# A change to a kernel

A Trainium2 kernel in Tile for eight cores. Each change is traced through the code before it is run; then its result is given, and at the end why.

## The inputs

From the reference program:

~~~python
kernel_name = 'mk_macaron_d2_jaxref_r4_25161d'
~~~

The reference program's inputs, by name, type and shape, before any split over the cores:

~~~text
L0_attn_x: bfloat16 [4, 512, 512]
L0_attn_qkv: bfloat16 [512, 1536]
L0_attn_o_proj: bfloat16 [512, 512]
L0_attn_gamma: bfloat16 [512]
L0_attn_beta: bfloat16 [512]
L0_ffn_W1: bfloat16 [2048, 512]
L0_ffn_W2: bfloat16 [512, 2048]
L0_ffn_W3: bfloat16 [2048, 512]
L1_attn_B: bfloat16 [256, 512]
L1_attn_C: bfloat16 [512, 256]
L1_attn_D: bfloat16 [512]
L1_ffn_gate_w: bfloat16 [1408, 512]
L1_ffn_up_w: bfloat16 [1408, 512]
L1_ffn_down_w: bfloat16 [512, 1408]
L1_ffn_gate_s: bfloat16 [1408]
L1_ffn_up_s: bfloat16 [1408]
L1_ffn_down_s: bfloat16 [512]
~~~

## The kernel

This version passes the check below. Lines that stand in the diff are not repeated here, as marked.

~~~python
import numpy as np
import ml_dtypes
import concourse.bass as bass
from concourse import mybir
from concourse.replica_groups import get_hbm_peer
BF = mybir.dt.bfloat16
F32 = mybir.dt.float32
ALU = mybir.AluOpType
ACT = mybir.ActivationFunctionType
AX = mybir.AxisListType
P = 128
D = 512
EPS = 1e-5
MASKED = -1e30
ALL = ("core_a", "core_b", "hbm")
GROUPS = [list(range(8))]
def input_shard_spec():
    return {
        "L0_attn_x": (("core_a", "core_b"), None, None),
        "L0_ffn_W1": (ALL, None),
        "L0_ffn_W2": (ALL, None),
        "L0_ffn_W3": (ALL, None),
        "L0_attn_o_proj": (None, "hbm"),
        "L1_attn_B": (ALL, None),
        "L1_attn_C": (ALL, None),
        "L1_ffn_gate_w": (ALL, None),
        "L1_ffn_up_w": (ALL, None),
        "L1_ffn_down_w": (ALL, None),
        "L1_ffn_gate_s": (ALL,),
        "L1_ffn_up_s": (ALL,),
        "L1_ffn_down_s": (ALL,),
    }
def _hadamard(n):
    h = np.ones((1, 1), np.float32)
    while h.shape[0] < n:
        h = np.block([[h, h], [h, -h]])
    return h
def _tables():
    ident = np.eye(P, dtype=np.float32)
    had = _hadamard(P)
    had16 = np.kron(np.eye(8, dtype=np.float32), _hadamard(16))
    const = np.concatenate([ident, had, had16], axis=1).astype(ml_dtypes.bfloat16)
    tri = np.where(np.arange(P)[None, :] <= np.arange(P)[:, None], 0.0, MASKED)
    zero = np.zeros((P, P))
    dead = np.full((P, P), MASKED)
    rows = []
    for h in range(2):
        rows.append(
            np.concatenate(
                [tri, zero if h else dead, zero, tri, zero, dead if h else zero], axis=1
            )
        )
    mask = np.concatenate(rows, axis=0).astype(ml_dtypes.bfloat16)
    return const, mask
def kernel(tc, ins, outs):
    nc = tc.nc
    out = outs[0]
    ins = {k: v[tuple(slice(None) for _ in v.shape)] for k, v in ins.items()}
    const_np, mask_np = _tables()
    const_d = nc.inline_tensor(const_np, name="k_const")
    mask_d = nc.inline_tensor(mask_np, name="k_mask")
    import contextlib
    with contextlib.ExitStack() as es:
        wp = es.enter_context(tc.sbuf_pool(name="wp", bufs=1))
        sp = es.enter_context(tc.sbuf_pool(name="sp", bufs=2))
# ... lines 66 to 72 stand in the diff
        nc.scalar.dma_start(out=w3n[:], in_=ins["L0_ffn_W3"].rearrange("(k p) d -> p k d", p=P))
        const = wp.tile([P, 3 * P], BF, name="const")
        nc.sync.dma_start(out=const[:], in_=const_d[:, :])
        ident = const[:, 0:P]
        had = const[:, P : 2 * P]
        had16 = const[:, 2 * P : 3 * P]
        w2n = wp.tile([P, 8, P], BF, name="w2n", tag="w2n")
        nc.sync.dma_start(
            out=w2n[:], in_=ins["L0_ffn_W2"].flatten().rearrange("(j p l) -> p j l", j=8, p=P)
        )
        pid_sc = nc.scalar.partition_id()
        h_sc = nc.scalar.snap(pid_sc % 2)
        x_in = ins["L0_attn_x"]
        xb = [wp.tile([P, D], BF, name=f"xb{t}") for t in range(2)]
        nc.scalar.dma_start(out=xb[0][:], in_=x_in[0, bass.ds(h_sc * P, P), :])
        nc.scalar.dma_start(out=xb[1][:], in_=x_in[0, bass.ds(384 - h_sc * P, P), :])
        half2 = wp.tile([P, 2], F32, name="half2")
        nc.gpsimd.memset(half2[:], -0.5)
        half = half2[:, 0:1]
        srow = wp.tile([16, P], BF, name="srow")
        nc.gpsimd.memset(srow[:], 0.0)
        m13 = [wp.tile([P, 1024], BF, name=f"m13_{k}", tag=f"m13_{k}") for k in range(2)]
        W13 = [wp.tile([P, 8, 2, 4, P], BF, name=f"W13_{k}") for k in range(2)]
        m2 = wp.tile([P, 16, 64], BF, name="m2")
        W2g = wp.tile([P, 8, 16, 64], BF, name="W2g")
        NI = 176
        mgu = wp.tile([P, 8, NI], BF, name="mgu")
        GU = wp.tile([P, 8, 8, NI], BF, name="GU")
        NM = 1472
        mm = wp.tile([P, NM], BF, name="mm")
        MM = wp.tile([P, 8, NM], BF, name="MM")
# ... lines 104 to 325 stand in the diff
        BTc = wp.tile([P, 4, 8, 32], BF, name="BTc", tag="wk")
# ... lines 327 to 393 stand in the diff
                    kvp[t][:], kv[t][:], remote_sem=cc.sems[5 + t], pid=peer.peer_pid,
                    routing_id=peer.peer_routing_id, dma_engine_mask=peer.peer_dma_mask,
# ... lines 396 to 425 stand in the diff
                    )
            sm = sp.tile([P, 4, P], F32, name="sm", tag="tmpf")
            nc.vector.tensor_tensor(
                out=sm[:, 0:nk, :], in0=sps[:, 0:nk, :],
                in1=mk.rearrange("p (a b) -> p a b", b=P), op=ALU.add,
            )
            nm = sp.tile([P, 1], F32, name="nm")
# ... lines 433 to 465 stand in the diff
                    nc.tensor.matmul(
                        pst[:, m, :], lhsT=BTf[:, k, m * P : (m + 1) * P], rhs=zT[:, k, :],
                        start=k == 0, stop=k == 3,
# ... lines 469 to 504 stand in the diff
~~~

## The check

Each version is built for the chip and then run in the instruction-level simulator with its race detector on. The run must end, and the outputs must be finite and agree with the reference within bounds. A version can fail by a data race, a semaphore race, a deadlock, NaN or inf, wrong values, a read of memory that it has not written, or a refusal by the build. The simulator fills memory that was never written with NaN and refuses most reads of bytes that still belong to an earlier tile. Tile gives a tile its slot at its first write; tiles of one tag take their slots in the order in which the code first writes them, while other ready work may be reordered; a deadlock over slots is found when the kernel is built.

## Change 1, to the kernel above

~~~diff
--- before.py
+++ after.py
@@ -66,7 +66,7 @@
         ps = es.enter_context(tc.psum_pool(name="ps", bufs=2))
         def psum(tag, shape, dt=F32):
             return ps.tile(shape, dt, name=f"ps_{tag}", tag=tag)
-        es.enter_context(tc.manual_schedule(engines={mybir.EngineType.Pool}))
+        es.enter_context(tc.manual_schedule())
         w1n = wp.tile([P, 2, D], BF, name="w1n", tag="w1n")
         nc.sync.dma_start(out=w1n[:], in_=ins["L0_ffn_W1"].rearrange("(k p) d -> p k d", p=P))
         w3n = wp.tile([P, 2, D], BF, name="w3n", tag="w3n")
@@ -104,222 +104,247 @@
         kvp = [wp.tile([P, 8, P], BF, name=f"kvp{t}") for t in range(2)]
         oall = [wp.tile([P, 8, D], BF, name=f"oall{t}") for t in range(2)]
         shared = [W13[0][:], W13[1][:], W2g[:], GU[:], MM[:]] + [w[:] for w in kvp + oall]
-        cc = es.enter_context(tc.collective(replica_groups=GROUPS, shared_outs=shared, sems=11))
+        cc = es.enter_context(tc.collective(replica_groups=GROUPS, shared_outs=shared, sems=12))
         flat = "R p f -> S p R f"
         def gather(i, dst, src, acq):
             inc = cc.remote_dma_broadcast_einops(dst, src, remote_sem=cc.sems[i], repeat=flat)
             cc.wait_inc(cc.sems[i], inc, acquire=[acq])
-        for hk in range(2):
-            pt = psum("tp", [P, 8, P], BF)
-            for w, src in enumerate((w1n, w3n)):
-                for dk in range(4):
-                    nc.tensor.transpose(
-                        pt[:, w * 4 + dk, :], src[:, hk, dk * P : (dk + 1) * P], ident
-                    )
-            nc.vector.tensor_copy(m13[hk][:, 0:512], pt[:, 0:4, :].rearrange("p a b -> p (a b)"))
-            nc.scalar.copy(m13[hk][:, 512:1024], pt[:, 4:8, :].rearrange("p a b -> p (a b)"))
-        gather(0, W13[0][:].rearrange("p r a b c -> p r (a b c)"), m13[0][:], W13[0][:])
-        def later(shape, name, tag=None):
-            w = wp.tile(shape, BF, name=name, tag=tag or name)
-            nc.gpsimd.memset(w[0:1, 0:1] if len(shape) == 2 else w[0:1, 0:1, 0:1], 0.0)
-            return w
-        def on_sync():
-            p = nc.sync.partition_id()
-            return nc.sync.snap(p % 2), nc.sync.snap(p // 2)
-        h_sp, dk_sp = on_sync()
         qkv = ins["L0_attn_qkv"]
-        wqv = later([P, 3 * D], "wqv")
+        wo = wp.tile([P, 4, 256], BF, name="wo")
+        nc.sync.dma_start(out=wo[:], in_=ins["L0_attn_o_proj"].rearrange("(k p) n -> p k n", p=P))
+        pid_sp = nc.sync.partition_id()
+        h_sp, dk_sp = nc.sync.snap(pid_sp % 2), nc.sync.snap(pid_sp // 2)
+        wqv = wp.tile([P, 3 * D], BF, name="wqv")
         nc.sync.dma_start(out=wqv[:], in_=qkv[bass.ds(dk_sp * P, P), :])
-        wk = later([P, 2, D], "wk")
+        wk = wp.tile([P, 2, D], BF, name="wk", tag="wk")
         nc.sync.dma_start(
             out=wk[:], in_=qkv[bass.ds(h_sp * 256, 256), D : 2 * D].rearrange("(k p) n -> p k n", p=P)
         )
-        wo = later([P, 4, 256], "wo")
-        nc.sync.dma_start(out=wo[:], in_=ins["L0_attn_o_proj"].rearrange("(k p) n -> p k n", p=P))
-        dnn = later([64, 1408], "dnn")
+        dnn = wp.tile([64, 1408], BF, name="dnn")
         nc.sync.dma_start(out=dnn[:], in_=ins["L1_ffn_down_w"][:, :])
-        bn_ = later([32, D], "bn_")
+        bn_ = wp.tile([32, D], BF, name="bn_")
         nc.sync.dma_start(out=bn_[:], in_=ins["L1_attn_B"][:, :])
-        cn_ = later([64, 256], "cn_")
+        cn_ = wp.tile([64, 256], BF, name="cn_")
         nc.sync.dma_start(out=cn_[:], in_=ins["L1_attn_C"][:, :])
         nc.sync.dma_start(out=srow[0:4, :], in_=ins["L0_attn_gamma"].rearrange("(k p) -> k p", p=P))
         nc.sync.dma_start(out=srow[4:8, :], in_=ins["L0_attn_beta"].rearrange("(k p) -> k p", p=P))
         nc.sync.dma_start(out=srow[12:13, 0:64], in_=ins["L1_ffn_down_s"].unsqueeze(0))
-        gun = later([P, 4, D], "gun")
         for w, nm in enumerate(("gate", "up")):
             ss = ins[f"L1_ffn_{nm}_s"].unsqueeze(0)
             nc.sync.dma_start(out=srow[8 + 2 * w : 9 + 2 * w, :], in_=ss[:, 0:P])
             nc.sync.dma_start(out=srow[9 + 2 * w : 10 + 2 * w, 0:48], in_=ss[:, P:NI])
-            src = ins[f"L1_ffn_{nm}_w"]
-            nc.sync.dma_start(out=gun[:, 2 * w, :], in_=src[0:P, :])
-            nc.sync.dma_start(out=gun[0:48, 2 * w + 1, :], in_=src[P:NI, :])
+        gun = wp.tile([P, 4, D], BF, name="gun")
         mask = wp.tile([P, 768], BF, name="mask")
-        nc.sync.dma_start(out=mask[:], in_=mask_d[bass.ds(h_sp * P, P), :])
         dvec = wp.tile([P, D], BF, name="dvec")
-        nc.sync.dma_start(out=dvec[:], in_=ins["L1_attn_D"].partition_broadcast(P))
-        gather(1, W13[1][:].rearrange("p r a b c -> p r (a b c)"), m13[1][:], W13[1][:])
-        def ln_stats(x):
-            st = sp.tile([P, 6], F32, name="st")
-            nc.vector.bn_stats(out=st[:], in_=x)
+        def late_loads():
+            for w in (gun[0:1, 0:1, 0:1], mask[0:1, 0:1], dvec[0:1, 0:1]):
+                nc.gpsimd.memset(w, 0.0)
+            nc.sync.dma_start(out=mask[:], in_=mask_d[bass.ds(h_sp * P, P), :])
+            for w, nm in enumerate(("gate", "up")):
+                src = ins[f"L1_ffn_{nm}_w"]
+                nc.sync.dma_start(out=gun[:, 2 * w, :], in_=src[0:P, :])
+                nc.sync.dma_start(out=gun[0:48, 2 * w + 1, :], in_=src[P:NI, :])
+            nc.sync.dma_start(out=dvec[:], in_=ins["L1_attn_D"].partition_broadcast(P))
+        def ln_start(x, attn=False, split=True):
+            st = sp.tile([P, 2, 6], F32, name="st")
+            for i in range(2):
+                nc.vector.bn_stats(out=st[:, i, :], in_=x[:, i * 256 : (i + 1) * 256])
             mv = sp.tile([P, 2], F32, name="mv")
             nc.vector.bn_aggr(out=mv[:], in_=st[:])
-            ve = sp.tile([P, 1], F32, name="ve")
+            ve = sp.tile([P, 2], F32, name="ve")
+            n = 1
+            if attn:
+                nc.vector.tensor_scalar(
+                    out=ve[:, 0:1], in0=mv[:, 1:2], scalar1=1.0 + EPS, scalar2=EPS * EPS, op0=ALU.mult, op1=ALU.add
+                )
+                n = 2
             nc.vector.tensor_scalar(
-                out=ve[:], in0=mv[:, 1:2], scalar1=EPS, scalar2=None, op0=ALU.add
-            )
-            r = sp.tile([P, 1], F32, name="r")
-            nc.gpsimd.tensor_tensor(out=r[:], in0=ve[:], in1=half, op=ALU.pow)
+                out=ve[:, n - 1 : n], in0=mv[:, 1:2], scalar1=EPS, scalar2=None, op0=ALU.add
+            )
+            r = sp.tile([P, 2], F32, name="r")
+            nc.gpsimd.tensor_tensor(out=r[:, 0:n], in0=ve[:, 0:n], in1=half2[:, 0:n], op=ALU.pow)
             return mv, r
         def normalize(x, mv, r):
             z = sp.tile([P, D], BF, name="z")
             nc.vector.tensor_scalar(
-                out=z[:], in0=x, scalar1=mv[:, 0:1], scalar2=r[:], op0=ALU.subtract, op1=ALU.mult
+                out=z[:], in0=x, scalar1=mv[:, 0:1], scalar2=r[:, 0:1], op0=ALU.subtract, op1=ALU.mult
             )
             return z
-        def transpose(z, dst, gb=None):
+        def transpose(z):
             pt = psum("tp", [P, 4, P], BF)
             for k in range(4):
                 nc.tensor.transpose(pt[:, k, :], z[:, k * P : (k + 1) * P], ident)
-            if gb is None:
-                nc.vector.tensor_copy(dst[:, 0:4, :], pt[:])
-            else:
-                for k in range(4):
-                    nc.vector.tensor_scalar(
-                        out=dst[:, k, :], in0=pt[:, k, :], scalar1=gb[0][:, k : k + 1],
-                        scalar2=gb[1][:, k : k + 1], op0=ALU.mult, op1=ALU.add,
-                    )
-        def ln_T(x, nm):
-            mv, r = ln_stats(x)
+            return pt
+        def ln_T(x, t, first=False):
+            yield 0, 0, 0
+            mv, r = ln_start(x)
+            yield 0, 0.9, 0
             z = normalize(x, mv, r)
-            zT = sp.tile([P, 4, P], BF, name=f"zT{nm}")
-            transpose(z, zT)
+            yield 0.3, 0.6, 0
+            pt = transpose(z)
+            zT = sp.tile([P, 4, P], BF, name=f"zT{t}")
+            nc.vector.tensor_copy(zT[:], pt[:])
             return z, zT
-        def up(zT, nchunk, lhs, t):
+        def up(zT, nchunk, lhs, t, nb=(0, 0)):
             hid = wp.tile([P, 16, P], BF, name=f"hid{t}", tag=f"hid{t}")
             c0 = 0
+            lat = 0.6
             while c0 < nchunk:
                 n = min(4, nchunk - c0)
                 g = psum("g", [P, 4, P])
                 u = psum("u", [P, 4, P])
+                s = sp.tile([P, 4, P], BF, name="s")
                 for w, dst in enumerate((g, u)):
+                    yield n * 0.265, lat, nb[c0 // 8]
+                    lat = 0
                     for j in range(n):
                         for k in range(4):
                             nc.tensor.matmul(
                                 dst[:, j, :], lhsT=lhs(c0 + j, w, k), rhs=zT[:, k, :],
                                 start=k == 0, stop=k == 3,
                             )
-                s = sp.tile([P, 4, P], BF, name="s")
-                nc.scalar.activation(s[:, 0:n, :], g[:, 0:n, :], ACT.Silu)
+                    if w == 0:
+                        nc.scalar.activation(s[:, 0:n, :], g[:, 0:n, :], ACT.Silu)
                 nc.vector.tensor_tensor(
                     out=hid[:, c0 : c0 + n, :], in0=s[:, 0:n, :], in1=u[:, 0:n, :], op=ALU.mult
                 )
                 c0 += n
             return hid
-        def down(hid, nchunk, rhs):
-            acc = psum("acc", [P, D])
-            for c in range(nchunk):
+        def ffn(x, zT, which, stage, t, nb=(0, 0, 0), last=False):
+            n = 16 if which == 0 else 11
+            lhs, rhs = (lhs0, rhs0) if which == 0 else (lhs1, rhs1)
+            hid = yield from up(zT, n, lhs, t, nb)
+            y = sp.tile([P, D], BF if last else F32, name=f"x{stage}_{t}", tag=f"xl{t}" if last else f"x{t}")
+            for h in range(2):
+                cols = slice(h * 256, (h + 1) * 256)
+                acc = psum("acc", [P, 256])
+                for c0 in range(0, n, 8):
+                    m = min(8, n - c0)
+                    yield m * 0.132, 0, nb[2]
+                    for c in range(c0, c0 + m):
+                        nc.tensor.matmul(
+                            acc[:], lhsT=hid[:, c, :], rhs=rhs(c, h), start=c == 0, stop=c == n - 1
+                        )
+                nc.vector.tensor_tensor(out=y[:, cols], in0=acc[:], in1=x[:, cols], op=ALU.add)
+                if last:
+                    yield from store(y, t, h)
+            return y[:]
+        scal = wp.tile([P, 16], F32, name="scal")
+        gus = scal[:, 8:12].rearrange("p (w q) -> p w q", w=2)
+        dns = scal[0:64, 12:13]
+        def prep():
+            for hk in range(2):
+                yield 0.9, 0, 0
+                pt = psum("tp", [P, 8, P], BF)
+                for w, src in enumerate((w1n, w3n)):
+                    for dk in range(4):
+                        nc.tensor.transpose(
+                            pt[:, w * 4 + dk, :], src[:, hk, dk * P : (dk + 1) * P], ident
+                        )
+                nc.vector.tensor_copy(m13[hk][:, 0:512], pt[:, 0:4, :].rearrange("p a b -> p (a b)"))
+                nc.scalar.copy(m13[hk][:, 512:1024], pt[:, 4:8, :].rearrange("p a b -> p (a b)"))
+                gather(hk, W13[hk][:].rearrange("p r a b c -> p r (a b c)"), m13[hk][:], W13[hk][:])
+            yield 0.8, 0.3, 0
+            t1 = wp.tile([P, 8, P], BF, name="t1", tag="t1")
+            for hf in range(2):
+                pt = psum("acc", [P, 4, P])
+                for j in range(4):
+                    nc.tensor.matmul(
+                        pt[:, j, :], lhsT=w2n[:, hf * 4 + j, :], rhs=had16, start=True, stop=True
+                    )
+                (nc.vector.tensor_copy if hf else nc.scalar.copy)(t1[:, hf * 4 : hf * 4 + 4, :], pt[:])
+            yield 0.8, 0.7, 0
+            w2scale = 0.5 / float(np.sqrt(2048.0))
+            for hf in range(2):
+                pt = psum("acc", [P, 4, 8, 16])
                 nc.tensor.matmul(
-                    acc[:], lhsT=hid[:, c, :], rhs=rhs(c), start=c == 0, stop=c == nchunk - 1
-                )
-            return acc
-        zT0 = [ln_T(xb[t][:], t)[1] for t in range(2)]
-        t1 = wp.tile([P, 8, P], BF, name="t1", tag="t1")
-        for hf in range(2):
-            pt = psum("acc", [P, 4, P])
+                    pt[:].rearrange("p j d c -> p (j d c)"),
+                    lhsT=had,
+                    rhs=t1[:, hf * 4 : hf * 4 + 4, :].rearrange("p j k -> p (j k)"),
+                    start=True,
+                    stop=True,
+                )
+                dst = m2[:, :, hf * 32 : (hf + 1) * 32].rearrange("p c (j d) -> p j d c", j=4)
+                for j in range(4):
+                    if j % 2:
+                        nc.vector.tensor_scalar(
+                            out=dst[:, j], in0=pt[:, j], scalar1=w2scale, scalar2=None, op0=ALU.mult
+                        )
+                    else:
+                        nc.scalar.mul(dst[:, j], pt[:, j], w2scale)
+            gather(2, W2g[:].rearrange("p r c d -> p r (c d)"), m2[:].rearrange("p c d -> p (c d)"), W2g[:])
+            late_loads()
+            yield 1.5, 0.3, T_FOLD
+            fqv = wp.tile([P, 8, P], BF, name="fqv")
+            fk = wp.tile([P, 4, 2, P], BF, name="fk")
+            pt = psum("tp", [P, 8, P], BF)
+            for j in range(4):
+                nc.tensor.transpose(pt[:, j, :], wqv[:, j * P : (j + 1) * P], ident)
+                nc.tensor.transpose(pt[:, 4 + j, :], wqv[:, 2 * D + j * P : 2 * D + (j + 1) * P], ident)
+            nc.vector.tensor_copy(fqv[:], pt[:])
+            pt = psum("tp", [P, 4, 2, P], BF)
+            for j in range(4):
+                for e in range(2):
+                    nc.tensor.transpose(pt[:, j, e, :], wk[:, e, j * P : (j + 1) * P], ident)
+            nc.vector.tensor_copy(fk[:], pt[:])
+            yield 0.9, 0.7, 0
+            pt = psum("acc", [P, 2, 256])
             for j in range(4):
                 nc.tensor.matmul(
-                    pt[:, j, :], lhsT=w2n[:, hf * 4 + j, :], rhs=had16, start=True, stop=True
-                )
-            (nc.vector.tensor_copy if hf else nc.scalar.copy)(t1[:, hf * 4 : hf * 4 + 4, :], pt[:])
-        w2scale = 0.5 / float(np.sqrt(2048.0))
-        for hf in range(2):
-            pt = psum("acc", [P, 4, 8, 16])
-            nc.tensor.matmul(
-                pt[:].rearrange("p j d c -> p (j d c)"),
-                lhsT=had,
-                rhs=t1[:, hf * 4 : hf * 4 + 4, :].rearrange("p j k -> p (j k)"),
-                start=True,
-                stop=True,
-            )
-            dst = m2[:, :, hf * 32 : (hf + 1) * 32].rearrange("p c (j d) -> p j d c", j=4)
+                    pt[:, 0, :], lhsT=fqv[:, j, :], rhs=fk[:, j].rearrange("p e n -> p (e n)"),
+                    start=j == 0, stop=j == 3,
+                )
             for j in range(4):
-                if j % 2:
+                nc.tensor.matmul(pt[:, 1, :], lhsT=fqv[:, 4 + j, :], rhs=wo[:, j, :], start=j == 0, stop=j == 3)
+            nc.scalar.copy(mm[:, 960:NM], pt[:].rearrange("p a b -> p (a b)"))
+            yield 0.1, 0, T_DN
+            pt = psum("tp", [P, 16], BF)
+            nc.tensor.transpose(pt[:], srow[:], ident[0:16, 0:16])
+            nc.vector.tensor_copy(scal[:], pt[:])
+            yield 0.8, 1.0, 0
+            dsc = wp.tile([64, 1408], BF, name="dsc")
+            dview = dnn[:].rearrange("p (r i) -> p r i", r=8)
+            dns2 = wp.tile([64, 1], F32, name="dns2")
+            nc.vector.tensor_scalar(out=dns2[:], in0=dns, scalar1=0.5, scalar2=None, op0=ALU.mult)
+            nc.vector.tensor_scalar(
+                out=dsc[:, 0:1024].rearrange("p (r i) -> p r i", r=8), in0=dview[:, :, 0:P],
+                scalar1=dns2[:], scalar2=None, op0=ALU.mult,
+            )
+            nc.vector.tensor_scalar(
+                out=dsc[:, 1024:1408].rearrange("p (r i) -> p r i", r=8), in0=dview[:, :, P:NI],
+                scalar1=dns2[:], scalar2=None, op0=ALU.mult,
+            )
+            pt = psum("tp", [P, 11, 64], BF)
+            for k in range(11):
+                nc.tensor.transpose(pt[:, k, :], dsc[:, k * P : (k + 1) * P], ident[0:64, 0:64])
+            nc.vector.tensor_copy(mm[:, 0:704], pt[:].rearrange("p a b -> p (a b)"))
+            pt = psum("tp", [P, 256], BF)
+            for k in range(4):
+                nc.tensor.transpose(
+                    pt[:, k * 32 : (k + 1) * 32], bn_[:, k * P : (k + 1) * P], ident[0:32, 0:32]
+                )
+            for k in range(2):
+                nc.tensor.transpose(
+                    pt[:, 128 + k * 64 : 192 + k * 64], cn_[:, k * P : (k + 1) * P], ident[0:64, 0:64]
+                )
+            nc.vector.tensor_copy(mm[:, 704:960], pt[:])
+            gather(3, MM[:], mm[:], MM[:])
+            for w in range(2):
+                for q, n in ((0, P), (1, 48)):
+                    yield 0.25, 0.3, T_GU
+                    ws = sp.tile([P, D], BF, name="ws", tag="s")
                     nc.vector.tensor_scalar(
-                        out=dst[:, j], in0=pt[:, j], scalar1=w2scale, scalar2=None, op0=ALU.mult
-                    )
-                else:
-                    nc.scalar.mul(dst[:, j], pt[:, j], w2scale)
-        gather(2, W2g[:].rearrange("p r c d -> p r (c d)"), m2[:].rearrange("p c d -> p (c d)"), W2g[:])
-        fqv = wp.tile([P, 8, P], BF, name="fqv")
-        fk = wp.tile([P, 4, 2, P], BF, name="fk")
-        pt = psum("tp", [P, 8, P], BF)
-        for j in range(4):
-            nc.tensor.transpose(pt[:, j, :], wqv[:, j * P : (j + 1) * P], ident)
-            nc.tensor.transpose(pt[:, 4 + j, :], wqv[:, 2 * D + j * P : 2 * D + (j + 1) * P], ident)
-        nc.vector.tensor_copy(fqv[:], pt[:])
-        pt = psum("tp", [P, 4, 2, P], BF)
-        for j in range(4):
-            for e in range(2):
-                nc.tensor.transpose(pt[:, j, e, :], wk[:, e, j * P : (j + 1) * P], ident)
-        nc.vector.tensor_copy(fk[:], pt[:])
-        pt = psum("acc", [P, 2, 256])
-        for j in range(4):
-            nc.tensor.matmul(
-                pt[:, 0, :], lhsT=fqv[:, j, :], rhs=fk[:, j].rearrange("p e n -> p (e n)"),
-                start=j == 0, stop=j == 3,
-            )
-        for j in range(4):
-            nc.tensor.matmul(pt[:, 1, :], lhsT=fqv[:, 4 + j, :], rhs=wo[:, j, :], start=j == 0, stop=j == 3)
-        nc.scalar.copy(mm[:, 960:NM], pt[:].rearrange("p a b -> p (a b)"))
-        scal = wp.tile([P, 16], F32, name="scal")
-        pt = psum("tp", [P, 16], BF)
-        nc.tensor.transpose(pt[:], srow[:], ident[0:16, 0:16])
-        nc.vector.tensor_copy(scal[:], pt[:])
-        gbf = scal
-        gus = scal[:, 8:12].rearrange("p (w q) -> p w q", w=2)
-        dns = scal[0:64, 12:13]
-        dsc = wp.tile([64, 1408], BF, name="dsc")
-        dview = dnn[:].rearrange("p (r i) -> p r i", r=8)
-        dns2 = wp.tile([64, 1], F32, name="dns2")
-        nc.vector.tensor_scalar(out=dns2[:], in0=dns, scalar1=0.5, scalar2=None, op0=ALU.mult)
-        nc.vector.tensor_scalar(
-            out=dsc[:, 0:1024].rearrange("p (r i) -> p r i", r=8), in0=dview[:, :, 0:P],
-            scalar1=dns2[:], scalar2=None, op0=ALU.mult,
-        )
-        nc.vector.tensor_scalar(
-            out=dsc[:, 1024:1408].rearrange("p (r i) -> p r i", r=8), in0=dview[:, :, P:NI],
-            scalar1=dns2[:], scalar2=None, op0=ALU.mult,
-        )
-        pt = psum("tp", [P, 11, 64], BF)
-        for k in range(11):
-            nc.tensor.transpose(pt[:, k, :], dsc[:, k * P : (k + 1) * P], ident[0:64, 0:64])
-        nc.vector.tensor_copy(mm[:, 0:704], pt[:].rearrange("p a b -> p (a b)"))
-        pt = psum("tp", [P, 256], BF)
-        for k in range(4):
-            nc.tensor.transpose(
-                pt[:, k * 32 : (k + 1) * 32], bn_[:, k * P : (k + 1) * P], ident[0:32, 0:32]
-            )
-        for k in range(2):
-            nc.tensor.transpose(
-                pt[:, 128 + k * 64 : 192 + k * 64], cn_[:, k * P : (k + 1) * P], ident[0:64, 0:64]
-            )
-        nc.vector.tensor_copy(mm[:, 704:960], pt[:])
-        gather(3, MM[:], mm[:], MM[:])
-        for w in range(2):
-            for q, n in ((0, P), (1, 48)):
-                ws = sp.tile([P, D], BF, name="ws", tag="s")
-                nc.vector.tensor_scalar(
-                    out=ws[0:n], in0=gun[0:n, 2 * w + q, :], scalar1=gus[0:n, w, q : q + 1], scalar2=None,
-                    op0=ALU.mult,
-                )
-                pt = psum("tp", [P, 4, P], BF)
-                for dk in range(4):
-                    nc.tensor.transpose(
-                        pt[:, dk, 0:n], ws[0:n, dk * P : (dk + 1) * P], ident[0:n, 0:n]
-                    )
-                (nc.vector.tensor_copy if q else nc.scalar.copy)(
-                    mgu[:, 4 * w : 4 * w + 4, q * P : q * P + n], pt[:, :, 0:n]
-                )
+                        out=ws[0:n], in0=gun[0:n, 2 * w + q, :], scalar1=gus[0:n, w, q : q + 1], scalar2=None,
+                        op0=ALU.mult,
+                    )
+                    pt = psum("tp", [P, 4, P], BF)
+                    for dk in range(4):
+                        nc.tensor.transpose(
+                            pt[:, dk, 0:n], ws[0:n, dk * P : (dk + 1) * P], ident[0:n, 0:n]
+                        )
+                    (nc.vector.tensor_copy if q else nc.scalar.copy)(
+                        mgu[:, 4 * w : 4 * w + 4, q * P : q * P + n], pt[:, :, 0:n]
+                    )
         DN = MM[:, :, 0:704].rearrange("p r (k d) -> p k r d", k=11)
         BT = MM[:, :, 704:832].rearrange("p r (k n) -> p k r n", k=4)
         CT = MM[:, :, 832:960].rearrange("p r (k d) -> p k r d", k=2)
@@ -327,67 +352,22 @@
         BTf = BTc[:].rearrange("p k r n -> p k (r n)")
         GT = wp.tile([P, 8, 8, 48], BF, name="GT")
         GTf = GT[:].rearrange("p k r i -> p k (r i)")
-        def regroup():
-            nc.vector.tensor_copy(BTc[:], BT)
-            for w in range(8):
-                nc.vector.tensor_copy(GT[:, w], GU[:, :, w, P:NI])
         def a_lhs(k, m):
             return MM[:, 2 * k + m // 2, 960 + (m % 2) * P : 1088 + (m % 2) * P]
         def m_rhs(k):
             return MM[:, 2 * k : 2 * k + 2, 1216:NM]
         def lhs0(c, w, k):
             return W13[c // 8][:, c % 8, w, k, :]
-        def rhs0(c):
-            return W2g[:, :, 2 * (c % 8) + c // 8, :]
+        def rhs0(c, h):
+            return W2g[:, 4 * h : 4 * h + 4, 2 * (c % 8) + c // 8, :]
         def lhs1(c, w, k):
             if c < 8:
                 return GU[:, c, 4 * w + k, 0:P]
             return GTf[:, 4 * w + k, (c - 8) * P : (c - 7) * P]
-        def rhs1(c):
-            return DN[:, c]
-        def ffn(x, z_T, which, stage, t, last=False):
-            n = 16 if which == 0 else 11
-            lhs, rhs = (lhs0, rhs0) if which == 0 else (lhs1, rhs1)
-            hid = up(z_T, n, lhs, t)
-            acc = down(hid, n, rhs)
-            y = sp.tile([P, D], BF if last else F32, name=f"x{stage}_{t}", tag=f"xl{t}" if last else f"x{t}")
-            nc.vector.tensor_tensor(out=y[:], in0=acc[:], in1=x, op=ALU.add)
-            return y[:]
+        def rhs1(c, h):
+            return DN[:, c, 4 * h : 4 * h + 4]
         kv = [wp.tile([P, 8, P], BF, name=f"kv{t}", tag=("w2n", "t1")[t]) for t in range(2)]
-        eps2 = EPS * EPS
-        def attn_prep(x, t):
-            st = sp.tile([P, 6], F32, name="st")
-            nc.vector.bn_stats(out=st[:], in_=x)
-            mv = sp.tile([P, 2], F32, name="mv")
-            nc.vector.bn_aggr(out=mv[:], in_=st[:])
-            ve = sp.tile([P, 2], F32, name="ve2")
-            nc.vector.tensor_scalar(
-                out=ve[:, 0:1], in0=mv[:, 1:2], scalar1=1.0 + EPS, scalar2=eps2, op0=ALU.mult, op1=ALU.add
-            )
-            nc.vector.tensor_scalar(
-                out=ve[:, 1:2], in0=mv[:, 1:2], scalar1=EPS, scalar2=None, op0=ALU.add
-            )
-            r = sp.tile([P, 2], F32, name="r2")
-            nc.gpsimd.tensor_tensor(out=r[:], in0=ve[:], in1=half2[:], op=ALU.pow)
-            z = normalize(x, mv, r[:, 0:1])
-            pt = psum("tp", [P, 4, P], BF)
-            for k in range(4):
-                nc.tensor.transpose(pt[:, k, :], z[:, k * P : (k + 1) * P], ident)
-            for k in range(4):
-                if k % 2:
-                    nc.scalar.activation(
-                        kv[t][:, k, :], pt[:, k, :], ACT.Identity, bias=gbf[:, 4 + k : 5 + k],
-                        scale=gbf[:, k : k + 1],
-                    )
-                else:
-                    nc.vector.tensor_scalar(
-                        out=kv[t][:, k, :], in0=pt[:, k, :], scalar1=gbf[:, k : k + 1],
-                        scalar2=gbf[:, 4 + k : 5 + k], op0=ALU.mult, op1=ALU.add,
-                    )
-            pv = psum("u", [P, D])
-            for k in range(4):
-                nc.tensor.matmul(pv[:], lhsT=kv[t][:, k, :], rhs=m_rhs(k), start=k == 0, stop=k == 3)
-            nc.vector.tensor_copy(kv[t][:, 4:8, :].rearrange("p a b -> p (a b)"), pv[:])
+        def send_kv(t):
             for arm in tc.SwitchCoreId([mybir.EngineType.Pool], n=128):
                 peer = get_hbm_peer(arm.pa)
                 cc.remote_dma(
@@ -396,30 +376,56 @@
                     local_sem=cc.sems[9 + t],
                 )
                 cc.wait_inc(cc.sems[9 + t], 16, acquire_for_writing=[kv[t][:]], block_collective=True)
-            if t == 0:
-                gather(4, GU[:].rearrange("p r k i -> p r (k i)"), mgu[:].rearrange("p k i -> p (k i)"), GU[:])
+            cc.wait_inc(cc.sems[5 + t], 16, acquire=[kvp[t][:]], expected_ns=2500)
+        def attn(x, t):
+            yield 0, 0, 0
+            mv, r = ln_start(x, attn=True)
+            yield 0, 0.9, 0
+            z = normalize(x, mv, r)
+            yield 0.3, 0.6, T_MM
+            pt = transpose(z)
+            for k in range(4):
+                if k % 2:
+                    nc.scalar.activation(
+                        kv[t][:, k, :], pt[:, k, :], ACT.Identity, bias=scal[:, 4 + k : 5 + k],
+                        scale=scal[:, k : k + 1],
+                    )
+                else:
+                    nc.vector.tensor_scalar(
+                        out=kv[t][:, k, :], in0=pt[:, k, :], scalar1=scal[:, k : k + 1],
+                        scalar2=scal[:, 4 + k : 5 + k], op0=ALU.mult, op1=ALU.add,
+                    )
+            yield 1.05, 0.8, 0
+            pv = psum("u", [P, D])
+            for k in range(4):
+                nc.tensor.matmul(pv[:], lhsT=kv[t][:, k, :], rhs=m_rhs(k), start=k == 0, stop=k == 3)
+            nc.scalar.copy(kv[t][:, 4:8, :].rearrange("p a b -> p (a b)"), pv[:])
+            send_kv(t)
+            yield 1.05, 0, 0
             pq = psum("g", [P, 4, P])
             for m in range(4):
                 for k in range(4):
                     nc.tensor.matmul(
                         pq[:, m, :], lhsT=a_lhs(k, m), rhs=kv[t][:, k, :], start=k == 0, stop=k == 3
                     )
-            q = sp.tile([P, 4, P], BF, name=f"qT{t}")
-            nc.scalar.mul(q[:], pq[:], 1.0 / float(np.sqrt(512.0)))
+            q = sp.tile([P, 4, P], BF, name="qT")
+            nc.vector.tensor_scalar(
+                out=q[:], in0=pq[:], scalar1=1.0 / float(np.sqrt(512.0)), scalar2=None, op0=ALU.mult
+            )
             z1 = sp.tile([P, D], F32, name="z1", tag="tmpf")
             nc.vector.tensor_scalar(
                 out=z1[:], in0=x, scalar1=mv[:, 0:1], scalar2=r[:, 1:2], op0=ALU.subtract, op1=ALU.mult
             )
             xz = wp.tile([P, D], F32, name=f"xz{t}", tag=("w1n", "w3n")[t])
             nc.gpsimd.tensor_tensor(out=xz[:], in0=x, in1=z1[:], op=ALU.add)
-            return q, xz
-        def attn(q, xz, t):
-            cc.wait_inc(cc.sems[5 + t], 16, acquire=[kvp[t][:]], expected_ns=2500)
+            if t == 0:
+                gather(4, GU[:].rearrange("p r k i -> p r (k i)"), mgu[:].rearrange("p k i -> p (k i)"), GU[:])
             keys = [kv[0], kvp[0]] if t == 0 else [kv[0], kv[1], kvp[0], kvp[1]]
             nk = len(keys)
             mk = mask[:, 0:256] if t == 0 else mask[:, 256:768]
             sps = psum("u", [P, 4, P])
             for i, kt in enumerate(keys):
+                yield 0.27, (0.7 if i == 0 else 0.9 if i == nk // 2 else 0), 0
                 for k in range(4):
                     nc.tensor.matmul(
                         sps[:, i, :], lhsT=q[:, k, :], rhs=kt[:, k, :], start=k == 0, stop=k == 3
@@ -433,33 +439,42 @@
             nc.vector.reduce_max(
                 out=nm[:], in_=sm[:, 0:nk, :].rearrange("p a b -> p (a b)"), axis=AX.X, negate=True
             )
+            yield 0, 1.3, 0
             pr = sp.tile([P, 4, P], BF, name="pr")
             rsum = sp.tile([P, 1], F32, name="rsum")
             nc.scalar.activation(pr[:, 0:nk, :], sm[:, 0:nk, :], ACT.Exp, bias=nm[:], accum_out=rsum[:])
-            rinv = sp.tile([P, 1], F32, name="rinv")
-            nc.vector.reciprocal(out=rinv[:], in_=rsum[:])
+            yield nk * 0.07, 0.8, 0
             ppt = psum("tp", [P, 4, P], BF)
             for i in range(nk):
                 nc.tensor.transpose(ppt[:, i, :], pr[:, i, :], ident)
             prT = sp.tile([P, 4, P], BF, name="prT")
             nc.vector.tensor_copy(prT[:, 0:nk, :], ppt[:, 0:nk, :])
-            acc = psum("acc", [P, D])
-            for i, kt in enumerate(keys):
-                nc.tensor.matmul(
-                    acc[:], lhsT=prT[:, i, :], rhs=kt[:, 4:8, :].rearrange("p a b -> p (a b)"),
-                    start=i == 0, stop=i == nk - 1,
-                )
+            rinv = sp.tile([P, 1], F32, name="rinv")
+            nc.vector.reciprocal(out=rinv[:], in_=rsum[:])
             y = sp.tile([P, D], F32, name=f"x2_{t}", tag=f"x{t}")
-            nc.vector.scalar_tensor_tensor(
-                out=y[:], in0=acc[:], scalar=rinv[:], in1=xz[:], op0=ALU.mult, op1=ALU.add
-            )
+            lat = 0.6
+            for h in range(2):
+                cols = slice(h * 256, (h + 1) * 256)
+                yield nk * 0.13, lat, 0
+                lat = 0
+                acc = psum("acc", [P, 256])
+                for i, kt in enumerate(keys):
+                    nc.tensor.matmul(
+                        acc[:], lhsT=prT[:, i, :],
+                        rhs=kt[:, 4 + 2 * h : 6 + 2 * h, :].rearrange("p a b -> p (a b)"),
+                        start=i == 0, stop=i == nk - 1,
+                    )
+                nc.vector.scalar_tensor_tensor(
+                    out=y[:, cols], in0=acc[:], scalar=rinv[:], in1=xz[:, cols], op0=ALU.mult, op1=ALU.add
+                )
             return y[:]
         def ssm(x, t):
-            z, zT = ln_T(x, t)
+            z, zT = yield from ln_T(x, t)
             dz = sp.tile([P, D], F32, name="dz", tag="tmpf")
             nc.gpsimd.tensor_tensor(out=dz[:], in0=z[:], in1=dvec[:], op=ALU.mult)
             xd = wp.tile([P, D], F32, name="xd", tag=("w1n", "w3n")[t])
             nc.gpsimd.tensor_tensor(out=xd[:], in0=dz[:], in1=x, op=ALU.add)
+            yield 0.53, 0.6, 0
             pst = psum("g", [P, 4, P])
             for m in range(2):
                 for k in range(4):
@@ -469,36 +484,73 @@
                     )
             stt = sp.tile([P, 2, P], BF, name="stt")
             nc.scalar.activation(stt[:], pst[:, 0:2, :], ACT.Tanh)
-            acc = psum("acc", [P, D])
-            for m in range(2):
-                nc.tensor.matmul(acc[:], lhsT=stt[:, m, :], rhs=CT[:, m], start=m == 0, stop=m == 1)
             y = sp.tile([P, D], F32, name=f"x5_{t}", tag=f"x{t}")
-            nc.vector.tensor_tensor(out=y[:], in0=acc[:], in1=xd[:], op=ALU.add)
+            lat = 0.5
+            for h in range(2):
+                cols = slice(h * 256, (h + 1) * 256)
+                yield 0.27, lat, 0
+                lat = 0
+                acc = psum("acc", [P, 256])
+                for m in range(2):
+                    nc.tensor.matmul(
+                        acc[:], lhsT=stt[:, m, :], rhs=CT[:, m, 4 * h : 4 * h + 4], start=m == 0, stop=m == 1
+                    )
+                nc.vector.tensor_tensor(out=y[:, cols], in0=acc[:], in1=xd[:, cols], op=ALU.add)
             return y[:]
-        def store(x, t):
-            inc = cc.remote_dma_broadcast_einops(oall[t][:], x, remote_sem=cc.sems[7 + t], repeat=flat)
-            cc.wait_inc(cc.sems[7 + t], inc, acquire=[oall[t][:]])
-            for h in range(2):
-                row = h * P if t == 0 else 384 - h * P
-                nc.sync.dma_start(
-                    out=out[:, row : row + P, :].rearrange("b p d -> p b d"),
-                    in_=oall[t][:].rearrange("p (b h) d -> p h b d", h=2)[:, h],
-                )
-        x = [xb[0][:], xb[1][:]]
-        zT = list(zT0)
-        for t in range(2):
-            x[t] = ffn(x[t], zT[t], 0, 1, t)
-            q, xz = attn_prep(x[t], t)
-            x[t] = attn(q, xz, t)
-            zT[t] = ln_T(x[t], t)[1]
-        regroup()
-        for t in range(2):
-            x[t] = ffn(x[t], zT[t], 0, 3, t)
-            zT[t] = ln_T(x[t], t)[1]
-        for t in range(2):
-            x[t] = ffn(x[t], zT[t], 1, 4, t)
-            x[t] = ssm(x[t], t)
-            zT[t] = ln_T(x[t], t)[1]
-        for t in range(2):
-            x[t] = ffn(x[t], zT[t], 1, 6, t, last=True)
-            store(x[t], t)
+        def store(y, t, h):
+            yield 0, 0, 0
+            if t == 0 and h == 0:
+                return
+            if t == 0:
+                inc = cc.remote_dma_broadcast_einops(oall[t][:], y[:], remote_sem=cc.sems[7], repeat=flat)
+                cc.wait_inc(cc.sems[7], inc, acquire=[oall[t][:]])
+                parts = [(0, 512)]
+            else:
+                cols = slice(h * 256, (h + 1) * 256)
+                dst = oall[t][:, :, cols]
+                sem = cc.sems[8 if h == 0 else 11]
+                inc = cc.remote_dma_broadcast_einops(dst, y[:, cols], remote_sem=sem, repeat=flat)
+                cc.wait_inc(sem, inc, acquire=[dst])
+                parts = [(h * 256, 256)]
+            for c, n in parts:
+                for hh in range(2):
+                    row = hh * P if t == 0 else 384 - hh * P
+                    nc.sync.dma_start(
+                        out=out[:, row : row + P, c : c + n].rearrange("b p d -> p b d"),
+                        in_=oall[t][:, :, c : c + n].rearrange("p (b h) d -> p h b d", h=2)[:, hh],
+                    )
+        T_H = (21.0, 27.0)
+        T_W2, T_FOLD, T_DN, T_MM, T_GU = 33.0, 17.0, 19.0, 41.0, 30.0
+        def regroup():
+            nc.vector.tensor_copy(BTc[:], BT)
+            for w in range(8):
+                nc.vector.tensor_copy(GT[:, w], GU[:, :, w, P:NI])
+        def stream(t):
+            x = xb[t][:]
+            yield 0, 0, 16.0
+            _, zT = yield from ln_T(x, t)
+            x = yield from ffn(x, zT, 0, 1, t, nb=T_H + (T_W2,))
+            x = yield from attn(x, t)
+            _, zT = yield from ln_T(x, t)
+            x = yield from ffn(x, zT, 0, 3, t)
+            if t == 0:
+                regroup()
+            _, zT = yield from ln_T(x, t)
+            x = yield from ffn(x, zT, 1, 4, t)
+            x = yield from ssm(x, t)
+            _, zT = yield from ln_T(x, t)
+            yield from ffn(x, zT, 1, 6, t, last=True)
+        now = 12.5
+        live = []
+        for order, gen in enumerate((prep(), stream(0), stream(1))):
+            live.append([order, gen, next(gen), now])
+        while live:
+            ready = [(max(end + req[1], req[2]), order, i) for i, (order, _, req, end) in enumerate(live)]
+            now = max(now, min(r[0] for r in ready))
+            i = min((r[1], r[2]) for r in ready if r[0] <= now)[1]
+            now += live[i][2][0]
+            live[i][3] = now
+            try:
+                live[i][2] = next(live[i][1])
+            except StopIteration:
+                live.pop(i)
~~~

### Trace

1. The hunks, in order.
   - `manual_schedule()` now covers every engine, not only Pool.
   - `sems=11` becomes 12.
   - The `later` memsets go. `gun`, `mask` and `dvec` load in `late_loads`.
   - LayerNorm becomes `ln_start`, with `st` [P,2,6] and `ve`/`r` [P,2].
   - Setup becomes the generator `prep()`, and each tile's work becomes `stream(t)`. `up`, `ffn`, `attn`, `ssm` and `store` yield `(cost, lat, nb)`.
   - `acc` becomes [P,256], used twice, with `rhs0`/`rhs1` taking `h`.
   - The wait on sem 5+t moves into `send_kv`.
   - The t=1 store uses sems 8 and 11.
   - A loop over `live` decides the order in which segments are written.

2. Semaphores. Gathers use 0 to 4, `kvp` uses 5 and 6, the stores use 7, 8 and 11, and local sends use 9 and 10. That is twelve indices, 0 to 11, matching `sems=12`. Each of the two t=1 broadcasts has its own semaphore and its own columns of `oall[1]`, so neither wait can be met by the other's increments.

3. Shapes. `W2g[:, 4*h : 4*h + 4, idx, :]` is 4×64 = 256 columns. `DN[:, c, 4*h : 4*h + 4]` and `CT[:, m, 4*h : 4*h + 4]` are also 256, and `kt[:, 4 + 2*h : 6 + 2*h, :]` is 2×128. All match `acc` [P,256], 1 KiB, inside one bank. PSUM holds tags tp, g, u and acc at two slots each, eight banks. LayerNorm keeps its meaning: in `attn`, `r[:, 0:1]` serves `normalize` and `r[:, 1:2]` serves `z1`, as the old `r2` did. The Pool `pow` touches SBUF only.

4. Are the new reads written first? `mask`, `gun` and `dvec` are loaded in `late_loads`, before any use in `attn`, the `ws` loop or `ssm`. `scal` is written in `prep`, long before `attn` passes `T_MM` = 41. `kv[1]` shares tag t1 with `t1`, and its tile() call now comes first; the slot goes by first write, and `t1` is written in `prep` well before 41. That ordering closes.

5. With all engines in manual order, each engine runs its instructions in the order the generators write them. The free slots of a tag must therefore suffice in that order: if a tile's first write precedes, in its own engine's order, the last reads of both tiles holding the tag's two slots, nothing can reorder the reads forward. So the live tiles per tag across yields must be counted.
   - `acc`: held across one yield by each stream; `prep` is done with it before `T_W2` = 33. Two at most.
   - `u`: `sps` held by each stream. Two at most.
   - `g`, `tp`: written and read in one segment.
   - `z`, `mv`, `r`, `tmpf`, `nm`, `pr`, `rsum`, `prT`, `rinv`, `qT`: one per stream.
   - `s`: in `up`, Silu writes it in the w=0 segment, and the multiply reads it in the w=1 segment after another yield. That makes one per stream. `prep` also writes `ws = sp.tile([P, D], BF, name="ws", tag="s")`, with `sp` at `bufs=2`. Can all three be live together?

6. The loop by hand, `prep` first (order 0). `now` = 12.5.
   - `prep` hk 0 at 13.4, hk 1 at 14.3; t1 ready 14.6, ends 15.4; the m2 segment is ready at 16.1.
   - Both streams start at 16.0, run `ln_start`, and are ready again at 16.9.
   - `prep` m2 ends 16.9; the fold is ready at 17.2. The streams normalize and are ready at 17.5.
   - `prep` fold ends 18.7, next ready 19.4. Stream 0 transposes to 19.0, stream 1 to 19.3. Both now ask for `up` with nb 21.
   - `prep` mm ends 20.3, scal 20.4; the next is ready at 21.4.

7. From 21, with segments of 4×0.265 = 1.06 and `nb[c0 // 8]` from (21, 27, 33).
   - 21.0: stream 0, c0=0, w=0, ends 22.06; Silu writes its first `s`.
   - 22.06: `prep` (ready 21.4) ends 22.86 with gather 3; its next request is `(0.25, 0.3, T_GU)`, ready at 30.
   - Stream 0: w=1 ends 23.92; c0=4 w=0 ends 24.98 and w=1 ends 26.04. Its c0=8 waits for 27.
   - 26.04: stream 1 is the only one ready; c0=0 w=0 ends 27.10 and writes its `s`. Its multiply needs another segment.
   - 27.10: stream 0 is ready (27) and has lower order than stream 1. c0=8 w=0 ends 28.16 and w=1 ends 29.22; those `s` reads finish and free that slot.
   - 29.22: stream 0, c0=12, w=0, ends 30.28 and writes `s`. Now two `s` tiles are live: stream 1's c0=0 and stream 0's c0=12.
   - 30.28: `prep` is ready since 30 and has order 0. Its segment ends 30.53 and writes `ws[0:n]` with `nc.vector.tensor_scalar`.

8. Does anything free a slot before that `ws` write? Both live `s` tiles are read only by `nc.vector.tensor_tensor(out=hid..., in0=s...)`, and both multiplies come in later segments, after `ws` in VectorE's order. The Trainium skill's PSUM page states that the VectorE queue is strict FIFO, and here the manual order fixes what goes in. So `ws` waits for a slot that only a later instruction on the same engine can free. The preceding times are constants with wide margins (30.28 against 30; 27.10 against 27), so the order does not vary by core or run.

9. Was the slot conflict possible before? The old code wrote all `ws` tiles before any call to `up`, so the shared tag never held three.

10. Remaining places, briefly. Stream 0 has priority, so it leads stream 1 to `regroup` and to `kv[0]`. Pool's waits follow the same order on every core. `xz`/`xd` reuse w1n and w3n only after `prep` read them. No earlier fault appears.

11. Forecast: three tiles of tag `s` are needed against two slots, with both releases behind the waiting write on VectorE. This is certain on the printed schedule and is met at build, ahead of any numerical question. A deadlock over slots is expected.

Verdict before the run: it deadlocks (chance of passing: 4 in 100).

### Result

The version deadlocked.

~~~text
concourse.bass_interp.DeadlockException: Deadlock detected!
Tile ws_483 (needed by I-484, InstTensorScalarPtr from kernel.py::336) is waiting for a slot of tag 's' of pool 'sp' (bufs=2); all of that tag's slots are held by s_296, s_465.
If the tiles on a line above must be live at the same time, raise bufs= for their tag or give some of them another tag.
Core 0, ins I-486, InstMatmult from kernel.py::342 deadlocked waiting for instruction I-484, InstTensorScalarPtr from kernel.py::336 to complete in instruction I-486
Core 0, ins I-487, InstMatmult from kernel.py::342 deadlocked waiting for instruction I-484, InstTensorScalarPtr from kernel.py::336 to complete in instruction I-487
Core 0, ins I-487, InstMatmult from kernel.py::342 deadlocked waiting for instruction I-486, InstMatmult from kernel.py::342 to start in instruction I-487
Core 0, ins I-488, InstMatmult from kernel.py::342 deadlocked waiting for instruction I-487, InstMatmult from kernel.py::342 to start in instruction I-488
Core 0, ins I-489, InstMatmult from kernel.py::342 deadlocked waiting for instruction I-487, InstMatmult from /
~~~

## Trying a fix

Steps 7 and 8 found this. Tile `ws_483`, written by I-484, is `prep`'s first `ws`; `s_296` is stream 1's c0=0 tile and `s_465` stream 0's c0=12 tile. Matmults I-486 and I-487 only follow. `ws` needs a slot outside tag `s`; `wk` is already idle.

~~~diff
--- before.py
+++ after.py
@@ -333,5 +333,5 @@
                 for q, n in ((0, P), (1, 48)):
                     yield 0.25, 0.3, T_GU
-                    ws = sp.tile([P, D], BF, name="ws", tag="s")
+                    ws = wp.tile([P, D], BF, name="ws", tag="wk")
                     nc.vector.tensor_scalar(
                         out=ws[0:n], in0=gun[0:n, 2 * w + q, :], scalar1=gus[0:n, w, q : q + 1], scalar2=None,
~~~

Tag `s` then holds one tile per stream. The single `wk` slot is free: its transposes into `fk` precede `ws`, each `ws` is read in its own segment, and `BTc` is first written in `regroup`, later. The 1 KiB `ws` fits the 2 KiB slot, whereas a new tag would add 2 KiB to a total near 206 KiB. A recount finds no other tag short. The remaining risk is a race or another wait that this deadlock hid. Chance of passing: 85 in 100.

The patched version passed the check.

The run confirms that, with `ws` in tag `wk`, the build finds no deadlock and the simulator finds no race or wrong value; the patched version was not run on a chip. The patch cures the fault for the check. It gives up the second slot for `ws`: each next `ws` write waits for the transposes of the one before. A tag of its own with `bufs=1` would be another place to mend; it would add 1 KiB, since the 2 KiB that the try counts are for two slots, as in `sp`. No run tested it.

## Why change 1 failed

By the stated check a tile gets its slot at its first write. Under `tc.manual_schedule()` each engine also keeps the order of the code, so no later read on the same engine can move ahead of that write to free a slot. Before the change only Pool was ordered by hand, and each `s` was written and read inside one pass of `up`'s loop, after all `ws` tiles.

On a chip. The build stops while the instructions are being ordered, so no program exists and nothing reaches a chip.

The trace in hindsight. Steps 5 to 8 decided it. A recount of steps 6 and 7 gives the same times, from 13.4 through 22.86, 26.04 and 27.10 to 30.28.

One phrase is false. Step 8 says the times have "wide margins"; they are 0.10 (27.10 against 27) and 0.28 (30.28 against 30). The certainty comes from their being host constants, so the conclusion stands.

Step 10 is partly a guess: that stream 0 "leads stream 1 to `regroup` and to `kv[0]`" was not traced that far. The failing run stopped at the slot and settled nothing about it. The patched version keeps the same order of segments and passed, so the check found no fault in that order, the stores, the semaphores or the values.

To carry over. When straight-line code becomes interleaved generators under a fixed engine order, count for each pool tag the tiles whose last read lies beyond a `yield`, over all generators sharing the tag, add one if another generator can write a tile of that tag meanwhile, even one read in its own segment as `ws` is, and compare the sum with `bufs`. Here that is two and one against two. A sum above `bufs` is a deadlock only where every read that could free a slot stands behind the waiting write, in its engine's order or through what depends on it. A read on another engine that depends on nothing behind that write can still free the slot.
